# A change to a kernel

A Trainium2 kernel in raw Bass. Each change is traced through the code before it is run; then its result is given, and at the end why.

## The inputs

From the reference program:

~~~python
kernel_name = 'mk_conv_preact_d1_conv_nchw128_846b3b'
_drawn_inputs = setup_inputs
def setup_inputs(seed: int = 0):
    np.random.seed(seed)
    _w = jnp.asarray
    def _rec_inputs():
        import jax
        import jax.numpy as jnp
        _gk = jax.random.key(seed)
        x = -0.0001142 + 0.9999 * jax.random.normal(jax.random.fold_in(_gk, 1), (64, 128, 36, 100), jnp.float32)
        return x
    x = _rec_inputs()
    def _L0_conv_setup():
        import jax, jax.numpy as jnp
        import numpy as np
        B, C, H, W = (64, 128, 36, 100)
        KSZ = 9
        PAD = 4
        key = jax.random.key(seed)
        k1, k2 = jax.random.split(key, 2)
        x = jax.random.normal(k1, (B, C, H, W), dtype=jnp.float32)
        kernel = jax.random.normal(k2, (C, KSZ, 1, C), dtype=jnp.float32) * 0.02
        bias = jnp.zeros((C,), dtype=jnp.float32)
        return {'x': x, 'kernel': kernel, 'bias': bias}
    _L0_conv_all = _L0_conv_setup()
    _L0_conv_in = {k: v for k, v in _L0_conv_all.items() if k in ('kernel', 'bias', )}
    del _L0_conv_all
    return {
        "x": x,
        "L0_conv_kernel": _L0_conv_in["kernel"],
        "L0_conv_bias": _L0_conv_in["bias"],
    }
def setup_inputs(seed=0):
    import zlib
    import numpy as np
    out = dict(_drawn_inputs(seed))
    spreads = {'L0_conv_bias': (0.0, 0.1)}
    factors = {}
    for name, (base, spread) in spreads.items():
        noise = np.random.default_rng([zlib.crc32(name.encode()), seed]).standard_normal(out[name].shape)
        drawn = base * np.exp(spread * noise) if base else spread * noise
        out[name] = jnp.asarray(drawn.astype(out[name].dtype))
    for name, factor in factors.items():
        out[name] = (out[name] * factor).astype(out[name].dtype)
    return out
~~~

## The kernel

This version passes the check below.

~~~python
import concourse.bass as bass
from concourse import mybir
from contextlib import ExitStack
def conv_scan_kernel(nc: bass.Bass, x: bass.AP, taps: bass.AP, bias: bass.AP, out: bass.AP):
    f32 = mybir.dt.float32
    f32r = mybir.dt.float32r
    ALU = mybir.AluOpType
    ACT = mybir.ActivationFunctionType
    IMAGES, C, H, W = x.shape
    TAPS = taps.shape[1]
    PAD = TAPS // 2
    NORM_GROUP = 4
    EPS = 1e-5
    G = 5
    GROUPS = -(-IMAGES // G)
    HALF = H // 2
    CHUNK = HALF // 2
    STATS_ROWS = (3, 3 + G)
    COLS = G * W
    U = W // 2
    PAIRS = TAPS // 2
    Q = W + 2 * PAD
    V = Q // 2
    YOUNG_SLOTS, OLD_SLOTS = 3, 5
    BN = CHUNK * W // 2
    BN_PER_IMAGE = 4 * 2
    EVEN_W, ODD_W, SUM_W, LAST_W = 0, PAIRS, 2 * PAIRS, 3 * PAIRS
    WEIGHTS = 3 * PAIRS + 1
    CHAINS = ("young", "old")
    x_view = x.rearrange("b c h w -> c b (h w)")
    out_view = out.rearrange("b c h w -> c b (h w)")
    def first_image(g):
        return 0 if isinstance(g, int) and g == 0 else g * G - (G * GROUPS - IMAGES)
    ctx = ExitStack()
    with ctx:
        def sb(name, shape, dt=f32):
            return ctx.enter_context(nc.sbuf_tensor(name, shape, dt))
        def sem(name):
            return ctx.enter_context(nc.semaphore(name))
        def pair_of(make, name):
            return {c: make(f"{name}_{c}") for c in CHAINS}
        x_young = sb("x_young", [C, YOUNG_SLOTS, G, CHUNK * W])
        x_old = sb("x_old", [C, OLD_SLOTS, G, CHUNK * W])
        x_ring = {"young": (x_young, YOUNG_SLOTS), "old": (x_old, OLD_SLOTS)}
        w_high = sb("w_high", [C, WEIGHTS, C], f32r)
        w_low = sb("w_low", [C, WEIGHTS, C], f32r)
        bias_col = sb("bias_col", [C, 1])
        y = pair_of(lambda n: sb(n, [C, COLS]), "y")
        shared = pair_of(lambda n: sb(n, [C, G * U]), "shared")
        x_norm = pair_of(lambda n: sb(n, [C, COLS]), "x_norm")
        qd_row = sb("qd_row", [C, 2, G, Q])
        q_row, d_row = qd_row[:, 0, :, :], qd_row[:, 1, :, :]
        high = pair_of(lambda n: sb(n, [C, 2, 2, G, V], f32r), "high")
        low = pair_of(lambda n: sb(n, [C, 2, 2, G, V], f32r), "low")
        group_mean = sb("group_mean", [C, C])
        bn = sb("bn", [C, G, BN_PER_IMAGE * 6])
        mean_var = sb("mean_var", [C, G, 2])
        stat = sb("stat", [C, 6, G])
        norm = pair_of(lambda n: sb(n, [C, 2, G]), "norm")
        y_ps = pair_of(lambda n: ctx.enter_context(nc.psum_tensor(n, [C, 512], f32)), "y_ps")
        sum_ps = pair_of(lambda n: ctx.enter_context(nc.psum_tensor(n, [C, 512], f32)), "sum_ps")
        stat_ps = ctx.enter_context(nc.psum_tensor("stat_ps", [C, 2, G], f32))
        spare = x_young[:, YOUNG_SLOTS - 1, :, :].rearrange("p g n -> p (g n)")
        w_raw = spare[:, 0:TAPS * C].rearrange("p (k o) -> p k o", k=TAPS)
        w_sum = spare[:, TAPS * C:(TAPS + PAIRS) * C].rearrange("p (k o) -> p k o", k=PAIRS)
        weights_loaded = sem("weights_loaded")
        first_loaded = [sem(f"first_loaded{n}") for n in range(4)]
        chunk_loaded = pair_of(sem, "chunk_loaded")
        chunk_stored = pair_of(sem, "chunk_stored")
        mask_cleared = sem("mask_cleared")
        mask_ready = sem("mask_ready")
        pads_cleared = sem("pads_cleared")
        sums_made = sem("sums_made")
        high_made = sem("high_made")
        weights_ready = sem("weights_ready")
        sum_done = pair_of(sem, "sum_done")
        y_done = pair_of(sem, "y_done")
        shared_ready = pair_of(sem, "shared_ready")
        norm_ready = pair_of(sem, "norm_ready")
        y_ready = pair_of(sem, "y_ready")
        q_ready = pair_of(sem, "q_ready")
        d_ready = pair_of(sem, "d_ready")
        high_ready = pair_of(sem, "high_ready")
        low_ready = pair_of(sem, "low_ready")
        row_final = pair_of(sem, "row_final")
        bn_taken = sem("bn_taken")
        stats_step = sem("stats_step")
        newton = sem("newton")
        mean_in = sem("mean_in")
        mean_out = sem("mean_out")
        var_in = sem("var_in")
        var_out = sem("var_out")
        var_eps = sem("var_eps")
        root_ready = sem("root_ready")
        scales_ready = sem("scales_ready")
        block = ctx.enter_context(nc.Block())
        def chunk_of(chain, phase):
            ring, slots = x_ring[chain]
            return (phase if chain == "young" else phase - 2) % slots
        def x_row(chain, slot, r):
            ring, _ = x_ring[chain]
            return ring[:, bass.ds(slot, 1), :, bass.ds(r * W, W)].rearrange("p s g w -> p (s g) w")
        def by_image(a):
            return a[:, :].rearrange("p (g w) -> p g w", g=G)
        S0, V0, VN = PAD - 2, (PAD - 2) // 2, U + 1
        def by_parity(part):
            return qd_row[:, part, :, S0:S0 + 2 * VN].rearrange("p g (v two) -> p two g v", two=2)
        def operand(a, part):
            return a[:, :, part, :, V0:V0 + VN]
        Q_PART, D_PART = -1, 0
        STAT_STEPS = 6
        @block.sync
        def _(sp):
            sp.dma_start(w_raw, taps.rearrange("c k one o -> c k (one o)")).then_inc(weights_loaded, 16)
            sp.dma_start(bias_col[:, :], bias.rearrange("(c one) -> c one", one=1)).then_inc(weights_loaded, 16)
            def load(chain, phase, group, k, done):
                ring, slots = x_ring[chain]
                row = k * CHUNK + (HALF if chain == "old" else 0)
                sp.dma_start(
                    ring[:, bass.ds(phase % slots, 1), :, :].rearrange("p s g n -> p (s g) n"),
                    x_view[:, bass.ds(first_image(group), G), row * W:(row + CHUNK) * W],
                ).then_inc(done, 16)
            for k in range(2):
                load("young", k, 0, k, first_loaded[2 * k])
                load("old", k, 0, k, first_loaded[2 * k + 1])
            def store(chain, phase, group, k):
                ring, slots = x_ring[chain]
                row = k * CHUNK + (HALF if chain == "old" else 0)
                sp.dma_start(
                    out_view[:, bass.ds(first_image(group), G), row * W:(row + CHUNK) * W],
                    ring[:, bass.ds(chunk_of(chain, phase), 1), :, :].rearrange("p s g n -> p (s g) n"),
                ).then_inc(chunk_stored[chain], 16)
            def period(i, young, old, ahead):
                for k in range(2):
                    p = 2 * i + k
                    if ahead:
                        if isinstance(i, int) and p == 0:
                            sp.wait_ge(weights_ready, 1)
                        else:
                            sp.wait_ge(chunk_stored["young"], 16 * p)
                        if not isinstance(i, int) or p > 2:
                            sp.wait_ge(chunk_stored["old"], 16 * (p - 2))
                        load("young", p + 2, i + 1, k, chunk_loaded["young"])
                        load("old", p + 2, i + 1, k, chunk_loaded["old"])
                    if young:
                        sp.wait_ge(row_final["young"], HALF * i + CHUNK * (k + 1))
                        store("young", p, i, k)
                    if old:
                        sp.wait_ge(row_final["old"], HALF * (i - 1) + CHUNK * (k + 1))
                        store("old", p, i - 1, k)
            period(0, True, False, True)
            period(1, True, True, True)
            with sp.Fori(2, GROUPS - 1) as i:
                period(i, True, True, True)
            period(GROUPS - 1, True, True, False)
            period(GROUPS, False, True, False)
            sp.wait_ge(chunk_stored["young"], 16 * 2 * GROUPS)
            sp.wait_ge(chunk_stored["old"], 16 * 2 * GROUPS)
        @block.gpsimd
        def _(pool):
            nc.gpsimd.memset(group_mean[:, :], 1.0 / NORM_GROUP).then_inc(mask_cleared, 1)
            blocks = group_mean[:, :].rearrange("p (a b) -> p a b", b=NORM_GROUP)
            pool.wait_ge(mask_cleared, 1)
            nc.gpsimd.affine_select(out=blocks, in_=blocks, compare_op=ALU.is_ge, fill=0.0, base=0,
                                    pattern=[[-NORM_GROUP, C // NORM_GROUP], [0, NORM_GROUP]],
                                    channel_multiplier=1).then_inc(mask_cleared, 1)
            pool.wait_ge(mask_cleared, 2)
            nc.gpsimd.affine_select(out=blocks, in_=blocks, compare_op=ALU.is_ge, fill=0.0,
                                    base=NORM_GROUP - 1,
                                    pattern=[[NORM_GROUP, C // NORM_GROUP], [0, NORM_GROUP]],
                                    channel_multiplier=-1).then_inc(mask_ready, 1)
        @block.tensor
        def _(pe):
            def products(bank, weight, moving, start=False, stop=False):
                return nc.tensor.matmul(bank, weight, moving, start=start, stop=stop,
                                        skip_group_check=True)
            def row(c, n):
                even, odd = y_ps[c][:, 0:G * U], y_ps[c][:, G * U:COLS]
                both, total = y_ps[c][:, 0:COLS], sum_ps[c][:, 0:G * U]
                def shared_sum(w, moving, start=False, stop=False):
                    for j in range(PAIRS):
                        last = products(total, w[:, SUM_W + j, :], moving[:, 1, 0, :, j:j + U],
                                        start and j == 0, stop and j == PAIRS - 1)
                    return last
                def last_tap(w, moving, start=False):
                    products(both, w[:, LAST_W, :], moving[:, :, 0, :, PAIRS:PAIRS + U], start)
                def differences(w, moving, stop=False):
                    for j in range(PAIRS):
                        products(even, w[:, EVEN_W + j, :], moving[:, 0, 1, :, j:j + U])
                        last = products(odd, w[:, ODD_W + j, :], moving[:, 1, 1, :, j:j + U],
                                        stop=stop and j == PAIRS - 1)
                    return last
                pe.wait_ge(high_ready[c], 2 * n + Q_PART)
                shared_sum(w_high, high[c], start=True)
                last_tap(w_high, high[c], start=True)
                shared_sum(w_low, high[c])
                last_tap(w_low, high[c])
                pe.wait_ge(low_ready[c], 2 * n + Q_PART)
                shared_sum(w_high, low[c], stop=True).then_inc(sum_done[c], 1)
                last_tap(w_high, low[c])
                pe.wait_ge(high_ready[c], 2 * n + D_PART)
                differences(w_high, high[c])
                differences(w_low, high[c])
                pe.wait_ge(low_ready[c], 2 * n + D_PART)
                differences(w_high, low[c], stop=True).then_inc(y_done[c], 1)
            def average_means(g):
                pe.wait_ge(mean_in, g)
                nc.tensor.matmul(stat_ps[:, 0, :], group_mean[:, :], stat[:, 0, :],
                                 start=True, stop=True).then_inc(mean_out, 1)
            def average_variances(g):
                pe.wait_ge(var_in, g)
                nc.tensor.matmul(stat_ps[:, 1, :], group_mean[:, :], stat[:, 1, :],
                                 start=True, stop=True).then_inc(var_out, 1)
            pe.wait_ge(mask_ready, 1)
            average_means(1)
            average_variances(1)
            pe.wait_ge(weights_ready, 1)
            def period(i, young, old, ahead):
                for k in range(2):
                    with pe.Fori(0, CHUNK - 1) as r:
                        plain(i, k, r, young, old)
                    if k == 1 and ahead:
                        average_means(i + 2)
                        if young:
                            row("young", HALF * i + HALF)
                        average_variances(i + 2)
                        if old:
                            row("old", HALF * (i - 1) + HALF)
                    else:
                        plain(i, k, CHUNK - 1, young, old)
            def plain(i, k, r, young, old):
                if young:
                    row("young", HALF * i + CHUNK * k + r + 1)
                if old:
                    row("old", HALF * (i - 1) + CHUNK * k + r + 1)
            period(0, True, False, True)
            with pe.Fori(1, GROUPS - 1) as i:
                period(i, True, True, True)
            period(GROUPS - 1, True, True, False)
            period(GROUPS, False, True, False)
        @block.scalar
        def _(act):
            def normalise(c, slot, r, scales):
                row = x_row(c, slot, r)
                for b in range(G):
                    last = nc.scalar.activation(by_image(x_norm[c])[:, b, :], row[:, b, :], ACT.Identity,
                                                scale=norm[scales][:, 0, b:b + 1],
                                                bias=norm[scales][:, 1, b:b + 1])
                last.then_inc(norm_ready[c], 1)
            def high_parts(c, n):
                for part, ready in enumerate((q_ready, d_ready)):
                    act.wait_ge(ready[c], n)
                    nc.scalar.activation(operand(high[c], part), by_parity(part),
                                         ACT.Copy).then_inc(high_ready[c], 1)
            def share(c, n):
                act.wait_ge(sum_done[c], n)
                nc.scalar.activation(shared[c][:, :], sum_ps[c][:, 0:G * U], ACT.Identity,
                                     bias=bias_col[:, 0:1]).then_inc(shared_ready[c], 1)
            def roots(g):
                act.wait_ge(var_eps, g)
                nc.scalar.activation(stat[:, 3, :], stat[:, 2, :], ACT.Sqrt).then_inc(root_ready, 1)
            roots(1)
            act.wait_ge(weights_loaded, 32)
            act.wait_ge(scales_ready, 1)
            act.wait_ge(pads_cleared, 1)
            normalise("young", 0, 0, "young")
            high_parts("young", 1)
            share("young", 1)
            normalise("young", 0, 1, "young")
            def period(i, young, old, ahead):
                for k in range(2):
                    p = 2 * i + k
                    ny, no = HALF * i + CHUNK * k + 1, HALF * (i - 1) + CHUNK * k + 1
                    def step(r, y_next, o_next):
                        if young:
                            high_parts("young", ny + r + 1)
                            share(*(("old", no + r) if old else ("young", ny + r + 1)))
                            if y_next:
                                normalise("young", *y_next)
                        if old:
                            high_parts("old", no + r + 1)
                            share(*(("young", ny + r + 1) if young else ("old", no + r + 1)))
                        if o_next:
                            normalise("old", *o_next)
                    def rows(slot_phase, r, on, c):
                        return (chunk_of(c, slot_phase), r, c) if on else None
                    with act.Fori(0, CHUNK - 2) as r:
                        step(r, rows(p, r + 2, young, "young"), rows(p, r + 2, old, "old"))
                    if k == 0:
                        for r in (CHUNK - 2, CHUNK - 1):
                            step(r, rows(p + 1, r + 2 - CHUNK, young, "young"),
                                 rows(p + 1, r + 2 - CHUNK, old, "old"))
                        continue
                    r = CHUNK - 2
                    step(r, None, (chunk_of("old", p + 1), 0, "young") if young else None)
                    r = CHUNK - 1
                    if young and ahead:
                        roots(i + 2)
                    if young and old:
                        share("old", no + r)
                    if young:
                        act.wait_ge(scales_ready, i + 2)
                        if ahead:
                            normalise("young", chunk_of("young", p + 1), 0, "young")
                            high_parts("young", ny + r + 1)
                            normalise("young", chunk_of("young", p + 1), 1, "young")
                        high_parts("old", no + r + 1)
                        share(*(("young", ny + r + 1) if ahead else ("old", no + r + 1)))
                        normalise("old", chunk_of("old", p + 1), 1, "old")
            period(0, True, False, True)
            with act.Fori(1, GROUPS - 1) as i:
                period(i, True, True, True)
            period(GROUPS - 1, True, True, False)
            period(GROUPS, False, True, False)
        @block.vector
        def _(dve):
            def clear(a):
                return nc.vector.memset(a, 0.0)
            for c in CHAINS:
                for a in (high[c], low[c]):
                    clear(a[:, :, :, :, :].bitcast(f32))
            clear(qd_row[:, :, :, :]).then_inc(pads_cleared, 1)
            dve.wait_ge(weights_loaded, 32)
            pair = w_raw[:, 0:2 * PAIRS, :].rearrange("p (j two) o -> p two j o", two=2)
            nc.vector.tensor_tensor(w_sum, pair[:, 0, :, :], pair[:, 1, :, :], ALU.add).then_inc(sums_made, 1)
            nc.vector.tensor_copy(w_high[:, EVEN_W:EVEN_W + PAIRS, :], pair[:, 0, :, :])
            nc.vector.tensor_scalar(w_high[:, ODD_W:ODD_W + PAIRS, :], pair[:, 1, :, :], -1.0, None, ALU.mult)
            dve.wait_ge(sums_made, 1)
            nc.vector.tensor_copy(w_high[:, SUM_W:SUM_W + PAIRS, :], w_sum)
            nc.vector.tensor_copy(w_high[:, LAST_W, :], w_raw[:, TAPS - 1, :]).then_inc(high_made, 1)
            dve.wait_ge(high_made, 1)
            def low_weights(at, n, full):
                return nc.vector.tensor_tensor(w_low[:, at:at + n, :], full,
                                               w_high[:, at:at + n, :].bitcast(f32), ALU.subtract)
            low_weights(EVEN_W, PAIRS, pair[:, 0, :, :])
            for j in range(PAIRS):
                nc.vector.scalar_tensor_tensor(w_low[:, ODD_W + j, :], pair[:, 1, j, :], -1.0,
                                               w_high[:, ODD_W + j, :].bitcast(f32), ALU.mult, ALU.subtract)
            low_weights(SUM_W, PAIRS, w_sum)
            low_weights(LAST_W, 1, w_raw[:, TAPS - 1:TAPS, :]).then_inc(weights_ready, 1)
            def bn_chunk(chain, slot, k, b):
                ring, _ = x_ring[chain]
                for half in range(2):
                    at = 6 * (4 * k + 2 * (chain == "old") + half)
                    last = nc.vector.bn_stats(
                        bn[:, bass.ds(b, 1), at:at + 6].rearrange("p b s -> p (b s)"),
                        ring[:, bass.ds(slot, 1), bass.ds(b, 1), half * BN:half * BN + BN]
                        .rearrange("p s b n -> p (s b n)"))
                return last
            def channel_stats(g):
                for b in range(G):
                    last = nc.vector.bn_aggr(mean_var[:, b, :], bn[:, b, :])
                base = STAT_STEPS * (g - 1)
                last.then_inc(stats_step, 1)
                dve.wait_ge(stats_step, base + 1)
                nc.vector.tensor_copy(stat[:, 0, :], mean_var[:, :, 0]).then_inc(mean_in, 1)
            def group_variance(g):
                base = STAT_STEPS * (g - 1)
                dve.wait_ge(mean_out, g)
                nc.vector.tensor_tensor(stat[:, 4, :], mean_var[:, :, 0], stat_ps[:, 0, :],
                                        ALU.subtract).then_inc(stats_step, 1)
                dve.wait_ge(stats_step, base + 2)
                nc.vector.tensor_tensor(stat[:, 5, :], stat[:, 4, :], stat[:, 4, :],
                                        ALU.mult).then_inc(stats_step, 1)
                dve.wait_ge(stats_step, base + 3)
                nc.vector.tensor_tensor(stat[:, 1, :], stat[:, 5, :], mean_var[:, :, 1],
                                        ALU.add).then_inc(var_in, 1)
            def variance_eps(g):
                dve.wait_ge(var_out, g)
                nc.vector.tensor_scalar(stat[:, 2, :], stat_ps[:, 1, :], EPS, None,
                                        ALU.add).then_inc(var_eps, 1)
            def scales(g, keep_old):
                base = STAT_STEPS * (g - 1)
                if keep_old:
                    dve.wait_ge(norm_ready["old"], HALF * (g - 2) + 1)
                    nc.vector.tensor_copy(norm["old"][:, :, :], norm["young"][:, :, :])
                dve.wait_ge(root_ready, g)
                nc.vector.reciprocal(stat[:, 4, :], stat[:, 3, :]).then_inc(stats_step, 1)
                dve.wait_ge(stats_step, base + 4)
                nc.vector.tensor_tensor(stat[:, 5, :], stat[:, 4, :], stat[:, 4, :],
                                        ALU.mult).then_inc(stats_step, 1)
                dve.wait_ge(stats_step, base + 5)
                nc.vector.tensor_tensor(stat[:, 3, :], stat[:, 5, :], stat[:, 2, :],
                                        ALU.mult).then_inc(stats_step, 1)
                dve.wait_ge(stats_step, base + 6)
                nc.vector.tensor_scalar(stat[:, 5, :], stat[:, 3, :], -0.5, 1.5, ALU.mult,
                                        ALU.add).then_inc(newton, 1)
                dve.wait_ge(newton, 2 * g - 1)
                nc.vector.tensor_tensor(norm["young"][:, 0, :], stat[:, 4, :], stat[:, 5, :],
                                        ALU.mult).then_inc(newton, 1)
                dve.wait_ge(newton, 2 * g)
                nc.vector.scalar_tensor_tensor(norm["young"][:, 1, :], stat_ps[:, 0, :], -1.0,
                                               norm["young"][:, 0, :], ALU.mult, ALU.mult).then_inc(scales_ready, 1)
            def finish_y(c, n):
                dve.wait_ge(shared_ready[c], n)
                dve.wait_ge(y_done[c], n)
                nc.vector.tensor_tensor(
                    y[c][:, :].rearrange("p (u two) -> p two u", two=2),
                    y_ps[c][:, 0:COLS].rearrange("p (two u) -> p two u", two=2),
                    shared[c][:, None, :].to_broadcast([C, 2, G * U]),
                    ALU.add).then_inc(y_ready[c], 1)
                dve.wait_ge(y_ready[c], n)
            def final(c, slot, r, n):
                row = x_row(c, slot, r)
                nc.vector.scalar_tensor_tensor(row, by_image(y[c]), 0.0, row, ALU.max,
                                               ALU.add).then_inc(row_final[c], 1)
            def next_input(c, carry, n, before, result=None, meanwhile=None):
                if before:
                    dve.wait_ge(low_ready[before[0]], 2 * before[1] + D_PART)
                dve.wait_ge(norm_ready[c], n)
                interior = q_row[:, :, PAD:PAD + W]
                if carry is None:
                    nc.vector.tensor_copy(interior, by_image(x_norm[c])).then_inc(q_ready[c], 1)
                else:
                    nc.vector.scalar_tensor_tensor(interior, by_image(y[carry]), 0.0, by_image(x_norm[c]),
                                                   ALU.max, ALU.add).then_inc(q_ready[c], 1)
                if meanwhile:
                    meanwhile()
                dve.wait_ge(q_ready[c], n)
                nc.vector.tensor_tensor(d_row[:, :, S0:PAD + W], q_row[:, :, S0:PAD + W],
                                        q_row[:, :, S0 + 1:PAD + W + 1], ALU.subtract).then_inc(d_ready[c], 1)
                if result:
                    final(c, *result)
                for part, count in enumerate((Q_PART, D_PART)):
                    dve.wait_ge(high_ready[c], 2 * n + count)
                    nc.vector.tensor_tensor(operand(low[c], part), by_parity(part),
                                            operand(high[c], part).bitcast(f32),
                                            ALU.subtract).then_inc(low_ready[c], 1)
                    if result and part == 0:
                        dve.wait_ge(row_final[c], result[2])
            for k in range(2):
                for n, chain in enumerate(CHAINS):
                    dve.wait_ge(first_loaded[2 * k + n], 16)
                    with dve.Fori(0, G) as b:
                        last = bn_chunk(chain, k, k, b)
                        if n == 1:
                            last.then_inc(bn_taken, 1)
            dve.wait_ge(bn_taken, 2 * G)
            channel_stats(1)
            group_variance(1)
            variance_eps(1)
            scales(1, False)
            dve.wait_ge(pads_cleared, 1)
            next_input("young", None, 1, None)
            def period(i, young, old, ahead):
                for k in range(2):
                    p = 2 * i + k
                    ny, no = HALF * i + CHUNK * k + 1, HALF * (i - 1) + CHUNK * k + 1
                    def step(r, stats=False, last_stats=False):
                        b = r - STATS_ROWS[0]
                        def bn_of(chain):
                            dve.wait_ge(chunk_loaded[chain], 16 * (p + 1))
                            ring, slots = x_ring[chain]
                            bn_chunk(chain, (p + 2) % slots, k, b)
                        def bn_of_all():
                            for chain in CHAINS:
                                bn_of(chain)
                        if young:
                            n = ny + r
                            finish_y("young", n)
                            next_input("young", "young", n + 1, ("old", no + r) if old else ("young", n),
                                       (chunk_of("young", p), r, n),
                                       None if not stats else bn_of_all if last_stats or not old
                                       else lambda: bn_of("young"))
                        if last_stats:
                            channel_stats(i + 2)
                        if old:
                            n = no + r
                            finish_y("old", n)
                            next_input("old", "old", n + 1, ("young", ny + r + 1) if young else ("old", n),
                                       (chunk_of("old", p), r, n),
                                       (lambda: bn_of("old")) if stats and not last_stats else None)
                        if last_stats:
                            group_variance(i + 2)
                    if ahead:
                        with dve.Fori(0, STATS_ROWS[0]) as r:
                            step(r)
                        with dve.Fori(STATS_ROWS[0], STATS_ROWS[1] - k) as r:
                            step(r, True)
                        if k == 1:
                            step(STATS_ROWS[1] - 1, True, True)
                    else:
                        with dve.Fori(0, CHUNK - 1) as r:
                            step(r)
                    r = CHUNK - 1
                    if k == 0:
                        step(r)
                        continue
                    ny, no = ny + r, no + r
                    before = ("old", no) if old else ("young", ny)
                    if young:
                        if ahead:
                            variance_eps(i + 2)
                            finish_y("young", ny)
                            scales(i + 2, True)
                            final("young", chunk_of("young", p), r, ny)
                            next_input("young", None, ny + 1, before)
                            before = ("young", ny + 1)
                        else:
                            finish_y("young", ny)
                            dve.wait_ge(norm_ready["old"], HALF * i + 1)
                            nc.vector.tensor_copy(norm["old"][:, :, :],
                                                  norm["young"][:, :, :]).then_inc(scales_ready, 1)
                            final("young", chunk_of("young", p), r, ny)
                        dve.wait_ge(row_final["young"], ny)
                    if old:
                        finish_y("old", no)
                        final("old", chunk_of("old", p), r, no)
                    if young:
                        next_input("old", "young", no + 1, before)
                    if old:
                        dve.wait_ge(row_final["old"], no)
            period(0, True, False, True)
            with dve.Fori(1, GROUPS - 1) as i:
                period(i, True, True, True)
            period(GROUPS - 1, True, True, False)
            period(GROUPS, False, True, False)
def kernel(x, L0_conv_kernel, L0_conv_bias):
    import numpy as np
    import concourse.bacc as bacc
    from concourse import mybir
    from concourse.bass_utils import run_bass_kernel_spmd
    nc = bacc.Bacc("TRN2", target_bir_lowering=False, num_devices=1)
    arrays, args = {}, []
    for name, a in (("x", x), ("taps", L0_conv_kernel), ("bias", L0_conv_bias)):
        a = np.ascontiguousarray(a)
        arrays[f"in_{name}"] = a
        args.append(nc.dram_tensor(f"in_{name}", a.shape, mybir.dt.from_np(a.dtype), kind="ExternalInput").ap())
    out = nc.dram_tensor("out", arrays["in_x"].shape, mybir.dt.float32, kind="ExternalOutput").ap()
    conv_scan_kernel(nc, *args, out)
    r = run_bass_kernel_spmd(nc, [arrays], core_ids=[0])
    return r.results[0]["out"]
~~~

## The check

Each version is built for the chip and then run in the instruction-level simulator with its race detector on. The run must end, and the outputs must be finite and agree with the reference within bounds. A version can fail by a data race, a semaphore race, a deadlock, NaN or inf, wrong values, a read of memory that it has not written, or a refusal by the build. The simulator fills memory that was never written with NaN and refuses most reads of bytes that still belong to an earlier tile.

## Change 1, to the kernel above

~~~diff
--- before.py
+++ after.py
@@ -15,12 +15,13 @@
     GROUPS = -(-IMAGES // G)
     HALF = H // 2
     CHUNK = HALF // 2
-    STATS_ROWS = (3, 3 + G)
+    STATS_ROWS = (2, 2 + G)
     COLS = G * W
     U = W // 2
     PAIRS = TAPS // 2
     Q = W + 2 * PAD
     V = Q // 2
+    STORED_ROWS = ((0, 6), (6, 9))
     YOUNG_SLOTS, OLD_SLOTS = 3, 5
     BN = CHUNK * W // 2
     BN_PER_IMAGE = 4 * 2
@@ -57,6 +58,7 @@
         mean_var = sb("mean_var", [C, G, 2])
         stat = sb("stat", [C, 6, G])
         norm = pair_of(lambda n: sb(n, [C, 2, G]), "norm")
+        norm_next = sb("norm_next", [C, 2, G])
         y_ps = pair_of(lambda n: ctx.enter_context(nc.psum_tensor(n, [C, 512], f32)), "y_ps")
         sum_ps = pair_of(lambda n: ctx.enter_context(nc.psum_tensor(n, [C, 512], f32)), "sum_ps")
         stat_ps = ctx.enter_context(nc.psum_tensor("stat_ps", [C, 2, G], f32))
@@ -85,7 +87,7 @@
         row_final = pair_of(sem, "row_final")
         bn_taken = sem("bn_taken")
         stats_step = sem("stats_step")
-        newton = sem("newton")
+        scales_kept = sem("scales_kept")
         mean_in = sem("mean_in")
         mean_out = sem("mean_out")
         var_in = sem("var_in")
@@ -108,7 +110,7 @@
         def operand(a, part):
             return a[:, :, part, :, V0:V0 + VN]
         Q_PART, D_PART = -1, 0
-        STAT_STEPS = 6
+        STAT_STEPS = 9
         @block.sync
         def _(sp):
             sp.dma_start(w_raw, taps.rearrange("c k one o -> c k (one o)")).then_inc(weights_loaded, 16)
@@ -123,12 +125,14 @@
             for k in range(2):
                 load("young", k, 0, k, first_loaded[2 * k])
                 load("old", k, 0, k, first_loaded[2 * k + 1])
-            def store(chain, phase, group, k):
+            STORED = 16 * len(STORED_ROWS)
+            def store(chain, phase, group, k, first, end):
                 ring, slots = x_ring[chain]
                 row = k * CHUNK + (HALF if chain == "old" else 0)
                 sp.dma_start(
-                    out_view[:, bass.ds(first_image(group), G), row * W:(row + CHUNK) * W],
-                    ring[:, bass.ds(chunk_of(chain, phase), 1), :, :].rearrange("p s g n -> p (s g) n"),
+                    out_view[:, bass.ds(first_image(group), G), (row + first) * W:(row + end) * W],
+                    ring[:, bass.ds(chunk_of(chain, phase), 1), :, first * W:end * W]
+                    .rearrange("p s g n -> p (s g) n"),
                 ).then_inc(chunk_stored[chain], 16)
             def period(i, young, old, ahead):
                 for k in range(2):
@@ -137,25 +141,26 @@
                         if isinstance(i, int) and p == 0:
                             sp.wait_ge(weights_ready, 1)
                         else:
-                            sp.wait_ge(chunk_stored["young"], 16 * p)
+                            sp.wait_ge(chunk_stored["young"], STORED * p)
                         if not isinstance(i, int) or p > 2:
-                            sp.wait_ge(chunk_stored["old"], 16 * (p - 2))
+                            sp.wait_ge(chunk_stored["old"], STORED * (p - 2))
                         load("young", p + 2, i + 1, k, chunk_loaded["young"])
                         load("old", p + 2, i + 1, k, chunk_loaded["old"])
-                    if young:
-                        sp.wait_ge(row_final["young"], HALF * i + CHUNK * (k + 1))
-                        store("young", p, i, k)
-                    if old:
-                        sp.wait_ge(row_final["old"], HALF * (i - 1) + CHUNK * (k + 1))
-                        store("old", p, i - 1, k)
+                    for first, end in STORED_ROWS:
+                        if young:
+                            sp.wait_ge(row_final["young"], HALF * i + CHUNK * k + end)
+                            store("young", p, i, k, first, end)
+                        if old:
+                            sp.wait_ge(row_final["old"], HALF * (i - 1) + CHUNK * k + end)
+                            store("old", p, i - 1, k, first, end)
             period(0, True, False, True)
             period(1, True, True, True)
             with sp.Fori(2, GROUPS - 1) as i:
                 period(i, True, True, True)
             period(GROUPS - 1, True, True, False)
             period(GROUPS, False, True, False)
-            sp.wait_ge(chunk_stored["young"], 16 * 2 * GROUPS)
-            sp.wait_ge(chunk_stored["old"], 16 * 2 * GROUPS)
+            sp.wait_ge(chunk_stored["young"], STORED * 2 * GROUPS)
+            sp.wait_ge(chunk_stored["old"], STORED * 2 * GROUPS)
         @block.gpsimd
         def _(pool):
             nc.gpsimd.memset(group_mean[:, :], 1.0 / NORM_GROUP).then_inc(mask_cleared, 1)
@@ -174,7 +179,7 @@
             def products(bank, weight, moving, start=False, stop=False):
                 return nc.tensor.matmul(bank, weight, moving, start=start, stop=stop,
                                         skip_group_check=True)
-            def row(c, n):
+            def row(c, n, meanwhile=None):
                 even, odd = y_ps[c][:, 0:G * U], y_ps[c][:, G * U:COLS]
                 both, total = y_ps[c][:, 0:COLS], sum_ps[c][:, 0:G * U]
                 def shared_sum(w, moving, start=False, stop=False):
@@ -198,6 +203,8 @@
                 pe.wait_ge(low_ready[c], 2 * n + Q_PART)
                 shared_sum(w_high, low[c], stop=True).then_inc(sum_done[c], 1)
                 last_tap(w_high, low[c])
+                if meanwhile:
+                    meanwhile()
                 pe.wait_ge(high_ready[c], 2 * n + D_PART)
                 differences(w_high, high[c])
                 differences(w_low, high[c])
@@ -221,9 +228,7 @@
                         plain(i, k, r, young, old)
                     if k == 1 and ahead:
                         average_means(i + 2)
-                        if young:
-                            row("young", HALF * i + HALF)
-                        average_variances(i + 2)
+                        row("young", HALF * i + HALF, lambda: average_variances(i + 2))
                         if old:
                             row("old", HALF * (i - 1) + HALF)
                     else:
@@ -271,12 +276,14 @@
                 for k in range(2):
                     p = 2 * i + k
                     ny, no = HALF * i + CHUNK * k + 1, HALF * (i - 1) + CHUNK * k + 1
-                    def step(r, y_next, o_next):
+                    def step(r, y_next, o_next, last_stats=False):
                         if young:
                             high_parts("young", ny + r + 1)
                             share(*(("old", no + r) if old else ("young", ny + r + 1)))
                             if y_next:
                                 normalise("young", *y_next)
+                        if last_stats:
+                            roots(i + 2)
                         if old:
                             high_parts("old", no + r + 1)
                             share(*(("young", ny + r + 1) if young else ("old", no + r + 1)))
@@ -292,10 +299,8 @@
                                  rows(p + 1, r + 2 - CHUNK, old, "old"))
                         continue
                     r = CHUNK - 2
-                    step(r, None, (chunk_of("old", p + 1), 0, "young") if young else None)
+                    step(r, None, (chunk_of("old", p + 1), 0, "young") if young else None, ahead)
                     r = CHUNK - 1
-                    if young and ahead:
-                        roots(i + 2)
                     if young and old:
                         share("old", no + r)
                     if young:
@@ -369,11 +374,8 @@
                 dve.wait_ge(var_out, g)
                 nc.vector.tensor_scalar(stat[:, 2, :], stat_ps[:, 1, :], EPS, None,
                                         ALU.add).then_inc(var_eps, 1)
-            def scales(g, keep_old):
+            def scales(g):
                 base = STAT_STEPS * (g - 1)
-                if keep_old:
-                    dve.wait_ge(norm_ready["old"], HALF * (g - 2) + 1)
-                    nc.vector.tensor_copy(norm["old"][:, :, :], norm["young"][:, :, :])
                 dve.wait_ge(root_ready, g)
                 nc.vector.reciprocal(stat[:, 4, :], stat[:, 3, :]).then_inc(stats_step, 1)
                 dve.wait_ge(stats_step, base + 4)
@@ -384,13 +386,24 @@
                                         ALU.mult).then_inc(stats_step, 1)
                 dve.wait_ge(stats_step, base + 6)
                 nc.vector.tensor_scalar(stat[:, 5, :], stat[:, 3, :], -0.5, 1.5, ALU.mult,
-                                        ALU.add).then_inc(newton, 1)
-                dve.wait_ge(newton, 2 * g - 1)
-                nc.vector.tensor_tensor(norm["young"][:, 0, :], stat[:, 4, :], stat[:, 5, :],
-                                        ALU.mult).then_inc(newton, 1)
-                dve.wait_ge(newton, 2 * g)
-                nc.vector.scalar_tensor_tensor(norm["young"][:, 1, :], stat_ps[:, 0, :], -1.0,
-                                               norm["young"][:, 0, :], ALU.mult, ALU.mult).then_inc(scales_ready, 1)
+                                        ALU.add).then_inc(stats_step, 1)
+                dve.wait_ge(stats_step, base + 7)
+                nc.vector.tensor_tensor(norm_next[:, 0, :], stat[:, 4, :], stat[:, 5, :],
+                                        ALU.mult).then_inc(stats_step, 1)
+                dve.wait_ge(stats_step, base + 8)
+                nc.vector.scalar_tensor_tensor(norm_next[:, 1, :], stat_ps[:, 0, :], -1.0,
+                                               norm_next[:, 0, :], ALU.mult, ALU.mult).then_inc(stats_step, 1)
+            def hand_scales(g, ahead):
+                if g > 1:
+                    dve.wait_ge(norm_ready["old"], HALF * (g - 2) + 1)
+                    last = nc.vector.tensor_copy(norm["old"][:, :, :], norm["young"][:, :, :])
+                    if ahead:
+                        last.then_inc(scales_kept, 1)
+                        dve.wait_ge(scales_kept, g - 1)
+                if ahead:
+                    dve.wait_ge(stats_step, STAT_STEPS * g)
+                    last = nc.vector.tensor_copy(norm["young"][:, :, :], norm_next[:, :, :])
+                last.then_inc(scales_ready, 1)
             def finish_y(c, n):
                 dve.wait_ge(shared_ready[c], n)
                 dve.wait_ge(y_done[c], n)
@@ -404,9 +417,15 @@
                 row = x_row(c, slot, r)
                 nc.vector.scalar_tensor_tensor(row, by_image(y[c]), 0.0, row, ALU.max,
                                                ALU.add).then_inc(row_final[c], 1)
-            def next_input(c, carry, n, before, result=None, meanwhile=None):
+            def low_part(c, n, part, count):
+                dve.wait_ge(high_ready[c], 2 * n + count)
+                nc.vector.tensor_tensor(operand(low[c], part), by_parity(part),
+                                        operand(high[c], part).bitcast(f32),
+                                        ALU.subtract).then_inc(low_ready[c], 1)
+            def next_input(c, carry, n, before, alone, result=None, meanwhile=None):
                 if before:
-                    dve.wait_ge(low_ready[before[0]], 2 * before[1] + D_PART)
+                    low_part(*before, 1, D_PART)
+                    dve.wait_ge(low_ready[before[0]], 2 * before[1] + Q_PART)
                 dve.wait_ge(norm_ready[c], n)
                 interior = q_row[:, :, PAD:PAD + W]
                 if carry is None:
@@ -414,20 +433,25 @@
                 else:
                     nc.vector.scalar_tensor_tensor(interior, by_image(y[carry]), 0.0, by_image(x_norm[c]),
                                                    ALU.max, ALU.add).then_inc(q_ready[c], 1)
-                if meanwhile:
+                if meanwhile and not alone:
                     meanwhile()
                 dve.wait_ge(q_ready[c], n)
+                if before:
+                    dve.wait_ge(low_ready[before[0]], 2 * before[1] + D_PART)
                 nc.vector.tensor_tensor(d_row[:, :, S0:PAD + W], q_row[:, :, S0:PAD + W],
                                         q_row[:, :, S0 + 1:PAD + W + 1], ALU.subtract).then_inc(d_ready[c], 1)
+                if result and not alone:
+                    final(c, *result)
+                low_part(c, n, 0, Q_PART)
+                if alone:
+                    low_part(c, n, 1, D_PART)
+                    if result:
+                        final(c, *result)
+                    if meanwhile:
+                        meanwhile()
+                    dve.wait_ge(low_ready[c], 2 * n + D_PART)
                 if result:
-                    final(c, *result)
-                for part, count in enumerate((Q_PART, D_PART)):
-                    dve.wait_ge(high_ready[c], 2 * n + count)
-                    nc.vector.tensor_tensor(operand(low[c], part), by_parity(part),
-                                            operand(high[c], part).bitcast(f32),
-                                            ALU.subtract).then_inc(low_ready[c], 1)
-                    if result and part == 0:
-                        dve.wait_ge(row_final[c], result[2])
+                    dve.wait_ge(row_final[c], result[2])
             for k in range(2):
                 for n, chain in enumerate(CHAINS):
                     dve.wait_ge(first_loaded[2 * k + n], 16)
@@ -439,9 +463,10 @@
             channel_stats(1)
             group_variance(1)
             variance_eps(1)
-            scales(1, False)
+            scales(1)
+            hand_scales(1, True)
             dve.wait_ge(pads_cleared, 1)
-            next_input("young", None, 1, None)
+            next_input("young", None, 1, None, True)
             def period(i, young, old, ahead):
                 for k in range(2):
                     p = 2 * i + k
@@ -458,27 +483,29 @@
                         if young:
                             n = ny + r
                             finish_y("young", n)
-                            next_input("young", "young", n + 1, ("old", no + r) if old else ("young", n),
+                            next_input("young", "young", n + 1, ("old", no + r) if old else None, not old,
                                        (chunk_of("young", p), r, n),
-                                       None if not stats else bn_of_all if last_stats or not old
-                                       else lambda: bn_of("young"))
+                                       None if not stats else (lambda: bn_of("young")) if old else bn_of_all)
                         if last_stats:
                             channel_stats(i + 2)
+                            group_variance(i + 2)
+                            if not old:
+                                variance_eps(i + 2)
                         if old:
                             n = no + r
                             finish_y("old", n)
-                            next_input("old", "old", n + 1, ("young", ny + r + 1) if young else ("old", n),
+                            next_input("old", "old", n + 1, ("young", ny + r + 1) if young else None, not young,
                                        (chunk_of("old", p), r, n),
-                                       (lambda: bn_of("old")) if stats and not last_stats else None)
+                                       (lambda: bn_of("old")) if stats else
+                                       (lambda: variance_eps(i + 2)) if last_stats else None)
                         if last_stats:
-                            group_variance(i + 2)
+                            scales(i + 2)
                     if ahead:
                         with dve.Fori(0, STATS_ROWS[0]) as r:
                             step(r)
-                        with dve.Fori(STATS_ROWS[0], STATS_ROWS[1] - k) as r:
+                        with dve.Fori(*STATS_ROWS) as r:
                             step(r, True)
-                        if k == 1:
-                            step(STATS_ROWS[1] - 1, True, True)
+                        step(CHUNK - 2, False, k == 1)
                     else:
                         with dve.Fori(0, CHUNK - 1) as r:
                             step(r)
@@ -487,27 +514,20 @@
                         step(r)
                         continue
                     ny, no = ny + r, no + r
-                    before = ("old", no) if old else ("young", ny)
+                    owed = ("old", no) if old else None
                     if young:
+                        hand_scales(i + 2, ahead)
+                        finish_y("young", ny)
+                        final("young", chunk_of("young", p), r, ny)
                         if ahead:
-                            variance_eps(i + 2)
-                            finish_y("young", ny)
-                            scales(i + 2, True)
-                            final("young", chunk_of("young", p), r, ny)
-                            next_input("young", None, ny + 1, before)
-                            before = ("young", ny + 1)
-                        else:
-                            finish_y("young", ny)
-                            dve.wait_ge(norm_ready["old"], HALF * i + 1)
-                            nc.vector.tensor_copy(norm["old"][:, :, :],
-                                                  norm["young"][:, :, :]).then_inc(scales_ready, 1)
-                            final("young", chunk_of("young", p), r, ny)
+                            next_input("young", None, ny + 1, owed, False)
+                            owed = ("young", ny + 1)
                         dve.wait_ge(row_final["young"], ny)
                     if old:
                         finish_y("old", no)
                         final("old", chunk_of("old", p), r, no)
                     if young:
-                        next_input("old", "young", no + 1, before)
+                        next_input("old", "young", no + 1, owed, not ahead)
                     if old:
                         dve.wait_ge(row_final["old"], no)
             period(0, True, False, True)
~~~

### Trace

1. Hunks in diff order.
- Constants: `STATS_ROWS` becomes (2, 7). New `STORED_ROWS` ((0,6),(6,9)), `norm_next` [C,2,5], semaphore `scales_kept` in place of `newton`, `STAT_STEPS` 9.
- sync: each chunk is stored in two DMAs, and `chunk_stored` counts 32 per chunk.
- tensor: `average_variances` moves inside the young row, before its D part.
- scalar: `roots` moves into step r=7.
- vector: `scales` writes `norm_next`; `hand_scales` copies it on. `next_input` leaves the D part of `low` owed unless `alone`, and the next `next_input` pays it through `before`. Step 7 and the chunk's last row are rearranged.

2. Numbers: GROUPS=13, HALF=18, CHUNK=9, G=5. `norm_next` adds 40 bytes per partition. The two x rings take 144000 bytes and everything else below 50000, so there is room inside about 208 KiB.

3. Do the split stores count right? When phase p loads, young stores issued are phases 0..p-1, two DMAs each: 32p, the number `STORED * p` waits for. Old stores issued are p-2 phases, matching `STORED * (p - 2)`. Each wait asks for every increment issued so far, so two transfers sharing one semaphore cannot satisfy it early. The end value is 32*26 = 832 per chain. Rows 0-5 go out after `row_final` reaches `HALF * i + CHUNK * k + 6` for young and `HALF * (i - 1) + CHUNK * k + 6` for old; later finals write other bytes of the slot. No overlap.

4. Do the statistics still cover all images? `dve.Fori(*STATS_ROWS)` runs r=2..6, b=0..4, for both k. `chunk_loaded` is awaited at 16*(p+1); the following load needs chunk p's finals, which come later, so only one load per chain is in flight there. `channel_stats` at r=7 comes after r=7's `finish_y`, whose wait on `y_ready` covers an instruction issued after the last `bn_stats`. Covered.

5. Do the `stats_step` counts fit? `channel_stats` gives 1, `group_variance` 2, and `scales` six (reciprocal, two products, Newton factor, two writes of `norm_next`): 9. `hand_scales` waits for 9g. These agree.

6. Can the moved statistics deadlock in a middle period, i=1, k=1, r=7? DVE runs young's `next_input` for row 36 and first pays `low_part("old", 17, 1, D_PART)`, so PE finishes old row 17 and reaches `average_means(3)`. `channel_stats` gives `mean_in` 3, PE gives `mean_out` 3, and `group_variance` gives `var_in` 3. PE does the Q part of young row 36 (its low Q exists), then `average_variances`. ACT has done young's high parts and `share("old", 17)` and now stands in `roots(3)`. DVE's old `next_input` pays young row 36's D, writes q using row 18's `norm_ready` from ACT's step 6, then `variance_eps(3)` releases ACT. ACT then makes the high parts of old row 18. This closes without a cycle.

7. In period 0, the first trip, `old` is false, so `alone` is true and both low parts of young row 18 are written before the statistics. `variance_eps(2)` runs directly; PE can reach `average_variances(2)` because row 18's Q parts exist. No cycle.

8. Is `norm` handed on safely? `hand_scales` waits for `norm_ready["old"]` at HALF*(g-2)+1. That normalise is ACT's last reader of the previous young scales and follows all readers of the old ones. `scales_kept` orders the two copies. `if g > 1` meets a loop value for i=1..11; the printed lines do not show how such a comparison is treated, and taking the branch is right there. `scales_ready` reaches 1, then 13 after i=11, and 14 from the i=12 branch, the value ACT awaits.

9. Are q and d overwritten too soon? With `before`, `low_part` waits for ACT's D read of `d_row`, the Q count is awaited before q is written, and the D count before `d_row` is written. With `before` absent, the earlier `alone` call ended on its D count. Ordered.

10. Is every owed D paid before something needs it? In an ahead period at r=8, k=1, `owed = ("old", no)`. `next_input("young", None, ny + 1, owed, False)` pays it before `finish_y("old", no)`. Young row ny+1's D is paid by the following old `next_input`. Good for i=1..11; for i=0 nothing is owed at first.

11. The same place with i=12, `period(GROUPS - 1, True, True, False)`: young and old true, ahead false. Row numbers: ny = 216+10+8 = 234, no = 198+10+8 = 216. The last loop trip, r=7, calls old `next_input` for row 216 with `alone = not young` = False. It does `low_part(c, n, 0, Q_PART)` only, so `low_ready["old"]` stands at 431 and row 216's D is owed.

12. Then at r=8: `hand_scales(14, False)`, `finish_y("young", 234)` (young 234's D was paid at r=7), `final`. `if ahead:` is skipped, so nothing pays. Next is `finish_y("old", no)`, whose `dve.wait_ge(y_done[c], n)` needs `y_done["old"]` at 216.

13. Who can raise it? PE's old row 216 reaches `pe.wait_ge(low_ready[c], 2 * n + D_PART)`, that is 432, before its last `differences` raises `y_done`. The 432nd increment comes from `low_part("old", 216, 1, D_PART)`, which sits in `next_input("old", "young", no + 1, owed, not ahead)`, behind the very `finish_y` that waits. Is there another writer of `low_ready["old"]`? Only `low_part` on DVE raises it, and DVE is blocked. The removed code wrote both parts in every `next_input`, so this wait was formerly satisfied.

14. So DVE waits for PE and PE for DVE, on every schedule. ACT stalls later on `q_ready["old"]` 217, and sync on the last finals. The old-only period 13 is never reached by DVE.

15. Weighing: no earlier race or miscount was found through i=11. The symbolic `g > 1` is the only build doubt, and the printed lines do not make it a fault. The hang in period 12 is certain, so a deadlock is forecast.

Verdict before the run: it deadlocks (chance of passing: 3 in 100).

### Result

The version deadlocked.

~~~text
DeadlockException: Deadlock detected!
simulate(): machine quiescent with 32 timeline(s) still parked — deadlock:
  core 0 I-1376: parked on SemWait { wait: SyncWait { sync_type: semaphore, id: 132, ant_name: Some("low_ready_old"), wait_mode: sem_ge_imm, wait_value: Some(432), wait_reg: None }, receive_overhead_ns: 29 }
  core 0 I-2637: parked on SemWait { wait: SyncWait { sync_type: semaphore, id: 126, ant_name: Some("q_ready_old"), wait_mode: sem_ge_imm, wait_value: Some(217), wait_reg: None }, receive_overhead_ns: 8 }
[cut]
~~~

## Trying a fix

Steps 11 to 13 found this fault. The first parked instruction waits for low_ready_old at 432, PE's D wait for old row 216; the second waits for q_ready_old at 217, ACT's next row. The rest is cut. A repair must pay the owed D part before `finish_y("old", no)` when `ahead` is false.

~~~diff
--- before.py
+++ after.py
@@ -523,4 +523,7 @@
                             next_input("young", None, ny + 1, owed, False)
                             owed = ("young", ny + 1)
+                        else:
+                            low_part(*owed, 1, D_PART)
+                            owed = None
                         dve.wait_ge(row_final["young"], ny)
                     if old:
~~~

The new `low_part` finds `high_ready["old"]` at 432, since ACT made those parts before `norm_ready["old"]` 217, and raises `low_ready["old"]` to 432. Clearing `owed` prevents a second increment; `y_done["old"]` 216 then orders the old reads before q and d are rewritten. Row 217 pays both parts, as period 13 expects. A hidden race, or the symbolic `g > 1` skipping its copy, remains possible, but neither is shown, so passing is likely. Chance of passing: 86 in 100.

The patched version passed the check.

The patched version passed, which confirms the forecast and shows no second fault in the simulator; it was not run on a chip. The patch cures the fault: row 216's D part is really written before `finish_y("old", no)`. It gives up the deferral of that one D part to the `next_input` of old row 217 in period 12; the other deferred D parts stay as the change made them. The printed periods show no other place to mend.

## Why change 1 failed

The rule comes from the code: an increment may not sit behind a wait that depends on it. Before the change, each `next_input` wrote both low parts of its own row, so no later call owed anything when `ahead` was false. A chip would hang as well (not run); the Trainium skill, under "Debugging Trainium Hangs", lists unsatisfiable semaphore waits among the causes.

The trace in hindsight. The forecast of a deadlock was right and reached the real cause. Steps 11 to 13 decided it. Recounted against the code: 144000 ring bytes, 832 as the end value of `chunk_stored` per chain, nine `stats_step` counts, rows 234 and 216, `scales_ready` 14.

Step 14 predicted ACT on `q_ready["old"]` 217, which the message confirms. Step 8 left open how `g > 1` on a loop value is treated; the build accepted it, and the right values of the patched version fit the branch being taken, since skipping it would leave stale scales in `norm["old"]`. The failing run could not vouch for steps 3 to 10 as a whole; the patched version ran to its end with no race reported, which agrees with them.

To carry over. When a change defers work so that a later call pays it, follow every specialised period, especially the last one that skips a branch. Check that the owed increment is issued before any wait on the same engine that depends on it.
